# A change to a kernel

A Trainium2 kernel in raw Bass. Each change is traced through the code before it is run; then its result is given, and at the end why.

## The inputs

From the reference program:

~~~python
kernel_name = 'mk_gnn_preln_d2_gnn_r8_310ea3'
~~~

The reference program's inputs, by name, type and shape:

~~~text
x: float32 [6250, 64]
src: int32 [206250]
dst: int32 [206250]
L0_gnn_W1: float32 [64, 128]
L0_gnn_b1: float32 [128]
L0_gnn_W2: float32 [128, 128]
L0_gnn_b2: float32 [128]
L0_gnn_W3: float32 [128, 128]
L0_gnn_b3: float32 [128]
L0_gnn_W4: float32 [128, 64]
L0_gnn_b4: float32 [64]
L1_gnn_WM1: float32 [64, 128]
L1_gnn_bM1: float32 [128]
L1_gnn_WM2: float32 [128, 128]
L1_gnn_bM2: float32 [128]
L1_gnn_WM3: float32 [128, 64]
L1_gnn_bM3: float32 [64]
L1_gnn_WU1: float32 [128, 128]
L1_gnn_bU1: float32 [128]
L1_gnn_WU2: float32 [128, 128]
L1_gnn_bU2: float32 [128]
L1_gnn_WU3: float32 [128, 64]
L1_gnn_bU3: float32 [64]
~~~

## The kernel

This version passes the check below. Parts that the changes do not touch are left out, as marked.

~~~python
from contextlib import ExitStack
import numpy as np
import concourse.bass as bass
from concourse import mybir
ACT = mybir.ActivationFunctionType
ALU = mybir.AluOpType
AX = mybir.AxisListType
F32 = mybir.dt.float32
F16 = mybir.dt.float16
BF16 = mybir.dt.bfloat16
FP8 = mybir.dt.float8e4
I32 = mybir.dt.int32
U16 = mybir.dt.uint16
U8 = mybir.dt.uint8
N = 6250
E = 206250
NB = 49
TAIL = N - 128 * 48
EP, EC = 125, 1650
RUN = 66
NPV = EC // RUN
NG = 25
SLOT = 64
NT = 13
TILE_BYTES = NB * 512
EPS = 1e-5
HIGH_NIBBLES = -0x0F0F0F10
ORDER1 = [0, 12] + list(range(1, 12))
ORDER2 = [11, 10, 12] + list(range(10))
ORDER3 = [9, 8, 7, 6, 5, 4, 3, 2, 1, 0, 12, 10, 11]
def tile_groups(t):
    return [24] if t == 12 else [2 * t, 2 * t + 1]
def tile_windows(t):
    return 53 if t == 12 else 256
def tile_blocks(t):
    return [(48, 0, TAIL)] if t == 12 else [(4 * t + j, 128 * j, 128) for j in range(4)]
def group_pairs(g):
    return 53 if g == 24 else 128
def rsqrt_steps(V, y, v, t, tok):
    a = V.do(lambda e: e.tensor_scalar(t.bitcast(I32), v.bitcast(I32), 1, None, op0=ALU.logical_shift_right), tok[0])
    yield
    a = V.do(lambda e: e.tensor_scalar(y.bitcast(I32), t.bitcast(I32), -1.0, float(0x5F3759DF), op0=ALU.mult,
                                       op1=ALU.add), a)
    yield
    for _ in range(3):
        a = V.do(lambda e: e.tensor_tensor(t, y, y, op=ALU.mult), a)
        yield
        a = V.do(lambda e: e.scalar_tensor_tensor(t, t, -0.5, v, op0=ALU.mult, op1=ALU.mult), a)
        yield
        a = V.do(lambda e: e.scalar_tensor_tensor(y, t, 1.5, y, op0=ALU.add, op1=ALU.mult), a)
        yield
    tok[0] = a
class Queue:
    def __init__(self, sem):
        self.sem = sem
        self.n = 0
        self.items = []
        self.seen = {}
    def wait(self, *tokens):
        for tok in tokens:
            if tok is None or tok[1] == 0:
                continue
            sem, v = tok
            if self.seen.get(id(sem), 0) < v:
                self.seen[id(sem)] = v
                self.items.append((None, sem, v))
    def do(self, f, *tokens, inc=True):
        self.wait(*tokens)
        if inc:
            self.n += 1
        self.items.append((f, self.sem if inc else None, 1))
        return (self.sem, self.n)
    def dma(self, f, line, *tokens):
        self.wait(*tokens)
        line.n += 16
        self.items.append((f, line.sem, 16))
        return (line.sem, line.n)
    def play(self, e):
        for f, sem, v in self.items:
            if f is None:
                e.wait_ge(sem, v)
            elif sem is None:
                f(e)
            else:
                f(e).then_inc(sem, v)
class Line:
    def __init__(self, sem):
        self.sem = sem
        self.n = 0
def general_path(nc, sem, at, d, ps, ID):
    NBLK, ROWS = NB * 128, NB * 128 + 128
    internal = lambda name, f, rows=NBLK: nc.dram_tensor(name, (rows, f), F32, kind="Internal").ap()
    xD, hD, h1D, x2D, h2D, yD, oD = (internal("g_" + n, f) for n, f in (
        ("x", 64), ("h", 64), ("h1", 128), ("x2", 64), ("h2", 64), ("y", 64), ("o", 64)))
    agg = [internal("g_agg1", 64, ROWS), internal("g_agg2", 128, ROWS), internal("g_agg3", 64, ROWS)]
    cur = [16512]
    def new(name, shape, dt=F32):
        o = cur[0]
        cur[0] += (int(np.prod(shape[1:])) * mybir.dt.size(dt) + 31) // 32 * 32
        return at("g_" + name, o, shape, dt)
    SI = new("src", [EP, EC], I32)
    DI = new("dst", [EP, EC], I32)
    DF = new("dstf", [EP, EC])
    ZERO = new("zero", [128, 50 * 128])
    W = {}
    for n, shape in (("W1", [64, 128]), ("W2", [128, 128]), ("W3", [128, 128]), ("W4", [128, 64]), ("WM1", [64, 128]),
                     ("WM2", [128, 128]), ("WM3", [128, 64]), ("WU1", [128, 128]), ("WU2", [128, 128]), ("WU3", [128, 64])):
        W[n] = new(n, shape)
    ROW = {n: new("r" + n, [128, f]) for n, f in (("b2", 128), ("b4", 64), ("bM3", 64), ("bU3", 64))}
    COL = {n: new("c" + n, [128, 1]) for n in ("b1", "b3", "bM1", "bM2", "bU1", "bU2")}
    LT = new("lower", [128, 128])
    DUMP = new("dump", [128, 1])
    IT = new("it", [128, 129], I32)
    SC = new("sc", [128, 1], I32)
    DC = new("dc", [128, 1])
    DB = new("db", [128, 128])
    EQ = new("eq", [128, 128])
    EL = new("el", [128, 128])
    ND = new("nd", [128, 4])
    TI = new("ti", [128, 1], I32)
    GV = new("gv", [128, 128])
    CV = new("cv", [128, 128])
    T1 = new("t1", [128, 128])
    T2 = new("t2", [128, 128])
    T3 = new("t3", [128, 128])
    T4 = new("t4", [128, 128])
    T5 = new("t5", [128, 128])
    SM = new("sm", [128, 16])
    assert cur[0] <= 16512 + 179968
    aside = sem("g_aside")
    programs = {n: [] for n in ("sync", "gpsimd", "vector", "scalar", "tensor")}
    before = [None]
    no = [0]
    def section(count, steps):
        no[0] += 1
        sems = {}
        total = {}
        lines = []
        for eng, f, inc in steps:
            key = eng if inc == 16 else "compute"
            if key not in sems:
                sems[key] = sem(f"g{no[0]}_{key}")
                total[key] = 0
            total[key] += inc
            lines.append([eng, f, inc, key, total[key]])
        start = before[0]
        for name in programs:
            mine = [k for k, l in enumerate(lines) if l[0] == name]
            if mine:
                programs[name].append((count, mine, lines, sems, total, start))
        key = lines[-1][3]
        before[0] = (sems[key], count * total[key] + int(count > 1))
    def play(name, e):
        for count, mine, lines, sems, total, start in programs[name]:
            if start is not None:
                e.wait_ge(*start)
            lk = lines[-1][3]
            first = {key: int(count > 1 and key == lk) for key in sems}
            if first[lk] and mine[0] == 0:
                e.sem_inc(sems[lk])
            def body(i):
                for k in mine:
                    eng, f, inc, key, _ = lines[k]
                    if k > 0:
                        pk, done = lines[k - 1][3], lines[k - 1][4]
                        e.wait_ge(sems[pk], i * total[pk] + (done + first[pk]))
                        if eng == "gpsimd" and inc == 16:
                            e.sem_inc(aside)
                    elif count > 1:
                        e.wait_ge(sems[lk], i * total[lk] + 1)
                    f(e, i).then_inc(sems[key], inc)
            if count == 1:
                body(0)
            else:
                with e.Fori(0, count) as i:
                    body(i)
        e.wait_ge(*before[0])
    sp = lambda dst_ap, src_ap: ("sync", lambda e, i: e.dma_start(dst_ap, src_ap), 16)
    ve = lambda f: ("vector", f, 1)
    ac = lambda f: ("scalar", f, 1)
    te = lambda f: ("tensor", f, 1)
    po = lambda f: ("gpsimd", f, 1)
    steps = [("vector", lambda e, i: e.memset(ZERO[:, :], 0.0), 1),
             sp(SI[:, :], d["src"].rearrange("(p c) -> p c", c=EC)), sp(DI[:, :], d["dst"].rearrange("(p c) -> p c", c=EC)),
             sp(xD[0:N, :], d["x"])]
    steps += [sp(W[n][:, :], d[n]) for n in W]
    steps += [sp(ROW[n][:, :], d[n].unsqueeze(0).to_broadcast([128, ROW[n].shape[1]])) for n in ROW]
    steps += [sp(COL[n][:, :], d[n].unsqueeze(1)) for n in COL]
    steps += [sp(xD[N:NBLK, :], ZERO[0:NBLK - N, 0:64])]
    for a, f in zip(agg, (64, 128, 64)):
        steps.append(sp(a.rearrange("(p c) f -> p (c f)", c=50), ZERO[:, 0:50 * f]))
    steps += [
        ve(lambda e, i: e.tensor_copy(DF[:, :], DI[:, :])),
        po(lambda e, i: e.iota(IT[:, 0:128], pattern=[[1, 128]], base=0, channel_multiplier=-1)),
        po(lambda e, i: e.iota(IT[:, 128:129], pattern=[[1, 1]], base=NBLK, channel_multiplier=1)),
        ve(lambda e, i: e.tensor_scalar(LT[:, :], IT[:, 0:128], 0.0, None, op0=ALU.is_lt)),
        ve(lambda e, i: e.tensor_copy(DUMP[:, :], IT[:, 128:129])),
    ]
    section(1, steps)
    def norm(v, o):
        w, y, t = SM[:, 8:9], SM[:, 9:10], SM[:, 10:11]
        return [
            ve(lambda e, i: e.bn_stats(SM[:, 0:6], v)),
            ve(lambda e, i: e.tensor_tensor(SM[:, 6:7], SM[:, 1:2], SM[:, 4:5], op=ALU.add)),
            ve(lambda e, i: e.tensor_tensor(SM[:, 7:8], SM[:, 1:2], SM[:, 4:5], op=ALU.subtract)),
# ... lines 206 to 221 left out
    def layer(o, w, v, b, f=128):
        return [te(lambda e, i: e.matmul(ps[0:128, 0, 0:128], w, v, start=True, stop=True)),
                ac(lambda e, i: e.activation(o, ps[0:128, 0, 0:128], ACT.Relu, bias=b))]
    def last_layer(o, w, v, row, f):
        return [te(lambda e, i: e.matmul(ps[:, 1, 0:f], v, w, start=True, stop=True)),
                ve(lambda e, i: e.tensor_tensor(o, ps[:, 1, 0:f], row, op=ALU.add))]
    def turn(o, v, f):
        return [te(lambda e, i: e.matmul(ps[0:f, 2, 0:128], v, ID[:, :], start=True, stop=True)),
                ac(lambda e, i: e.activation(o, ps[0:f, 2, 0:128], ACT.Copy))]
# ... lines 231 to 285 left out
def build_gnn(nc, x, src, dst, W1, b1, W2, b2, W3, b3, W4, b4,
              WM1, bM1, WM2, bM2, WM3, bM3, WU1, bU1, WU2, bU2, WU3, bU3, out, dbg=None):
    ctx = ExitStack()
    sem = lambda name: ctx.enter_context(nc.semaphore(name))
    top = [16512]
    def region(nbytes):
        at = top[0]
        top[0] += (nbytes + 31) // 32 * 32
        assert top[0] <= 229344, top[0]
        return at
    def at(name, offset, shape, dt):
        return nc.alloc_sbuf_tensor_at(name, shape, dt, offset=offset)
    def new(name, shape, dt):
        size = int(np.prod(shape[1:])) * mybir.dt.size(dt)
        return at(name, region(size), shape, dt)
    def area(start, size):
        cur = [start]
        def take(name, shape, dt):
            o = cur[0]
            cur[0] += (int(np.prod(shape[1:])) * mybir.dt.size(dt) + 31) // 32 * 32
            assert cur[0] <= start + size, (name, cur[0] - start, size)
            return at(name, o, shape, dt)
        return take
# ... lines 309 to 314 left out
    OHB = [at(f"ohb{i}", rOH + i * 46080, [128, 256, 32], I32) for i in range(2)]
    OHA = [at(f"oha{i}", rOH + i * 46080 + 32768, [128, 256, 13], I32) for i in range(2)]
# ... lines 317 to 319 left out
    XR = later("xr", [128, NB, 64], F32)
    HH = later("hh", [128, 4, 128], F16)
    SC3 = {n: later(f"{n}3", [128, 128], F32) for n in ("wa", "wb", "wc", "sr", "sv")}
    SC3.update({n: later(f"{n}3", [128, 128], I32) for n in ("se", "si")})
    AV = {}
# ... lines 325 to 329 left out
    def counts(i, t):
        return AV[i, t == 12]
    def a8(i, t):
        return counts(i, t)[:].rearrange("p a w -> p (a w)").bitcast(FP8).rearrange("p (a n) -> p a n", a=NB)
    def flat_tile(i, t):
        return counts(i, t)[:].rearrange("p a w -> p (a w)").bitcast(U8)
    early = area(rOH + 46080, 46080)
    DSTS = early("dsts", [EP, EC], I32)
    SRCS = early("srcs", [EP, EC], I32)
    TAB = early("tab", [EP, EC, 2], I32)
    TMP = early("tabtmp", [EP, EC], I32)
    TMP2 = early("tabtmp2", [EP, EC], I32)
    early = area(rA[0], TILE_BYTES)
    LOW = early("low", [EP, NPV, 256], BF16)
    GCUM = early("gcum", [EP, NPV, NG], BF16)
    GONE = early("gone", [EP, NPV, NG], BF16)
    IOT = early("iot", [128, 256], BF16)
    GIO = early("gio", [128, NG], F32)
    GII = early("gii", [128, NG], I32)
    PU = early("pu", [EP, NPV], I32)
    PG = early("pg", [EP, NPV], I32)
    PUF = early("puf", [EP, NPV], F32)
    PGF = early("pgf", [EP, NPV], F32)
    early = area(rA[1], TILE_BYTES)
    X0 = early("x0", [128, NB, 64], F32)
    HF = early("hf", [128, NB, 64], F32)
    ID = new("ident", [128, 128], F32)
    IDB = new("identb", [128, 128], BF16)
    IDH = new("identh", [128, 128], F16)
# ... lines 359 to 367 left out
    WUT = at("wut", rWUH, [128, 128], F32)
    WUH, WUL = (at("wu1" + n, rWUH + o, [128, 128], F16) for n, o in (("h", 0), ("l", 256)))
    WUZ = new("wuz", [128, 128], F32)
# ... lines 371 to 376 left out
    COLS = new("cols", [128, 16], F32)
    DF = new("df", [128, NG, 2], F32)
    D16 = new("d16", [128, NG, 2], I32)
    IDX = new("idx", [128, NG, 2], I32)
    BASE = new("base", [128, NG, 2], F32)
    PTR = new("ptr", [128, NG, 2], I32)
    PTF = new("ptf", [128, 4], F32)
    CNT = new("cnt", [128, 4], F32)
    VAL = new("val", [128, NT], F32)
    BIA = new("bia", [128, 512], BF16)
    ONB = new("onb", [128, 128], BF16)
    ST = new("st", [128, NB, 6], F32)
    LN = new("ln", [128, 6, NB], F32)
    FLG = new("flg", [128, 8], F32)
    FLI = new("fli", [1, 1], I32)
    ONE = new("one", [128, 1], F32)
    VT2 = new("vt2", [128, 49], F32)
    rZ = region(3 * 2048)
    ZT, RT, VT = (at(n, rZ + 2048 * i, [128, 512], F32) for i, n in enumerate(("zt", "rt", "vt")))
    early = area(rZ, 3 * 2048)
    SC = {n: early(f"{n}1", [128, 128], F32) for n in ("wa", "wb", "wc")}
    SC.update({n: early(f"{n}1", [128, 128], I32) for n in ("se", "si")})
    SC["sr"] = early("sr1", [128, 128], F32)
    BP = [early(f"bp{i}", [128, 128], BF16) for i in range(3)]
    UCA = new("uca", [128, 8], F32)
    early = area(rZ + 2 * 2048, 2048)
    SV = SC["sv"] = early("sv", [128, 128], F32)
# ... lines 404 to 406 left out
    RB = [gat(f"rb{i}", [128, 4, RUN], I32) for i in range(2)]
    REC = [gat(f"rec{i}", [128, 4, SLOT, 2], I32) for i in range(2)]
    FX = gat("fx", [128, 256], I32)
    FB = gat("fb", [128, 256], I32)
    FK = gat("fk", [128, 256], BF16)
    TF = [gat(f"tf{i}", [128, 4, 256], BF16) for i in range(2)]
    RM = gat("rm", [128, 4, RUN], BF16)
    gat = area(rG, gsize)
    ACC = gat("acc", [128, 1568], I32)
    rQ1 = rG + 6272
    Q1 = gat("q1", [128, 512], F32)
    OT = [gat(f"ot{i}", [128, 4, 64], F32) for i in range(2)]
    HN = gat("hn", [128, 4, 64], F32)
    ps = ctx.enter_context(nc.psum_tensor("ps", [128, 8, 512], F32))
    psb = lambda: ps[:, 6, :].bitcast(BF16).rearrange("p (k w) -> p k w", k=4)
    tabD = nc.dram_tensor("tabD", (E, 2), I32, kind="Internal").ap()
    AD = nc.dram_tensor("AD", (NT, 128, TILE_BYTES), U8, kind="Internal").ap()
    S = Queue(sem("sp"))
    P = Queue(sem("pool"))
    V = Queue(sem("dve"))
    A = Queue(sem("act"))
    T = Queue(sem("pe"))
    line = lambda name: Line(sem("d_" + name))
    def pool(f, *tokens):
        return P.do(f, (P.sem, P.n), *tokens)
    bc = lambda ap, shape: ap.to_broadcast(shape)
    ld = {}
    def load(q, name, dst_ap, src_ap, *tok):
        ld[name] = q.dma(lambda e: e.dma_start(dst_ap, src_ap), line(name), *tok)
# ... lines 436 to 443 left out
    CI = {n: i for i, n in enumerate(["b1", "b3", "bM1", "bM2", "bU1", "bU2"])}
# ... lines 445 to 447 left out
    PHALF = COLS[:, 6:7]
    S3C = COLS[:, 7:8]
    S2C = COLS[:, 8:9]
    UC = COLS[:, 9:10]
    C520 = COLS[0:64, 10:11]
    C8 = COLS[0:64, 11:12]
    SIXTEEN = COLS[:, 12:13]
    EXPECT = COLS[:, 13:14]
    M1C = COLS[:, 14:15]
    U1C = COLS[:, 15:16]
    load(S, "b2", B2R[:, :], bc(b2.unsqueeze(0), [128, 128]))
    load(S, "w3", W3S[:, :], W3)
    load(S, "w4", W4T[:, :], W4)
    load(S, "b4", B4R[:, :], bc(b4.unsqueeze(0), [128, 64]))
# ... lines 462 to 473 left out
    IOTI = RT[:, 0:256].bitcast(I32)
# ... lines 475 to 479 left out
    IDI = VT[:, 0:128].bitcast(I32)
# ... lines 481 to 484 left out
    DFI = VT[:, 128:178].bitcast(I32)
# ... lines 486 to 509 left out
    C = ps[:, 7, 0:50].rearrange("p (r g) -> p r g", r=2)
# ... lines 511 to 529 left out
        t_tabD.append(S.dma(lambda e, c=c: e.dma_start(tabP[:, 2 * c.start:2 * c.stop],
                                                       TAB[:, c, :].rearrange("p c w -> p (c w)")), line(f"tab{ch}"), t_tab))
# ... lines 532 to 541 left out
    def gather_runs(s):
        t = ORDER1[s]
        toks = []
        for q, g in enumerate(tile_groups(t)):
            n = group_pairs(g)
            for r in range(2):
                c = 2 * q + r
                toks.append(P.dma(lambda e, c=c, g=g, r=r, n=n: e.indirect_dma_start(
                    RB[s % 2][0:n, c, :], None, dstR,
                    bass.IndirectOffsetOnAxis(ap=IDX[:].rearrange("p g r -> p (g r)")[0:n, 2 * g + r:2 * g + r + 1], axis=0)),
                    l_rb[s % 2][c], t_idx, t_rm.get(s - 2)))
        t_r[s] = toks
    def refine(s):
        t = ORDER1[s]
        gs = tile_groups(t)
        n, g0, m = group_pairs(gs[0]), gs[0], 2 * len(gs)
        flat = lambda b: b[:].rearrange("p g r -> p (g r)")[0:n, 2 * g0:2 * g0 + m]
        t_rm[s] = V.do(lambda e: e.tensor_tensor(RM[0:n, 0:m, :], RB[s % 2][0:n, 0:m, :],
                                                 bc(flat(DF).unsqueeze(2), [n, m, RUN]), op=ALU.is_lt),
                       *t_r[s], t_df)
        a = V.do(lambda e: e.tensor_reduce(CNT[0:n, 0:m], RM[0:n, 0:m, :], axis=AX.X, op=ALU.add), t_rm[s])
        a = V.do(lambda e: e.tensor_tensor(PTF[0:n, 0:m], CNT[0:n, 0:m], flat(BASE), op=ALU.add), a, t_base)
        t_ptr[s] = V.do(lambda e: e.tensor_scalar(flat(PTR), PTF[0:n, 0:m], float(E - SLOT), None, op0=ALU.min), a)
    def gather_edges(s):
        t = ORDER1[s]
        toks = []
        for q, g in enumerate(tile_groups(t)):
            n = group_pairs(g)
            for r in range(2):
                c = 2 * q + r
                toks.append(P.dma(lambda e, c=c, g=g, r=r, n=n: e.indirect_dma_start(
                    REC[s % 2][0:n, c].rearrange("p k w -> p (k w)"), None, tabD,
                    bass.IndirectOffsetOnAxis(ap=PTR[:].rearrange("p g r -> p (g r)")[0:n, 2 * g + r:2 * g + r + 1], axis=0)),
                    l_rec[s % 2][c], t_ptr[s], *t_tabD, t_tr.get(s - 2)))
        t_k[s] = toks
    def fields(s):
        t = ORDER1[s]
        gs = tile_groups(t)
        n, g0, m = group_pairs(gs[0]), gs[0], 2 * len(gs)
        w0 = REC[s % 2][0:n, 0:m, :, 0]
        d16 = bc(D16[:].rearrange("p g r -> p (g r)")[0:n, 2 * g0:2 * g0 + m].unsqueeze(2), [n, m, SLOT])
        cut = lambda b: b[0:n, 0:64 * m].rearrange("p (c k) -> p c k", k=SLOT)
        a = t_fx[s] = V.do(lambda e: e.scalar_tensor_tensor(cut(FX), w0, 9, d16, op0=ALU.logical_shift_right,
                                                  op1=ALU.bitwise_xor), *t_k[s], t_d16, t_fld.get(s - 1))
        t_fb[s] = V.do(lambda e: e.tensor_scalar(cut(FB), w0, 124, 0x4000, op0=ALU.bitwise_and, op1=ALU.bitwise_or),
                       t_tr.get(s - 1))
    def high_digit(s):
        t = ORDER1[s]
        n, m = group_pairs(tile_groups(t)[0]), 2 * len(tile_groups(t))
        t_fld[s] = A.do(lambda e: e.activation(FK[0:n, 0:64 * m], FX[0:n, 0:64 * m], ACT.Relu, bias=SIXTEEN[0:n, :],
                                               scale=-1.0, accum_out=VAL[0:n, t:t + 1]), t_fx[s], t_tr.get(s - 1), t_cst)
# ... lines 593 to 606 left out
    def take_fields(s):
        w = tile_windows(ORDER1[s])
        A.do(lambda e: e.activation(TF[s % 2][:, 0:2, 0:w], psb()[:, 0:2, 0:w], ACT.Copy), t_tr[s], t_oh.get(s - 2))
        yield
        t_tf[s] = t_tf["bank6"] = A.do(lambda e: e.activation(TF[s % 2][:, 2:4, 0:w], psb()[:, 2:4, 0:w], ACT.Copy,
                                                              scale=PHALF), t_cst)
# ... lines 613 to 625 left out
    def units(t):
        w = tile_windows(t)
        u = []
        for a in range(0, w, 20):
            n = min(20, w - a)
            u.append((a, [n // 2, n // 2] if n % 2 == 0 else [min(10, n), n - min(10, n)]))
        return u
    t_bk = {}
# ... lines 634 to 636 left out
    def build_unit(s, u):
# ... lines 638 to 651 left out
        buf = counts(s % 2, t)
        A.wait(tok, t_c, tk.get("h1") if s else None)
        if ns[0] == ns[1]:
            n = ns[0]
            t_bk[pair] = A.do(lambda e: e.activation(
                buf[:, :, a:a + 2 * n].rearrange("p a (h w) -> p h w a", h=2),
                ps[:, 2 * pair:2 * pair + 2, 0:49 * n].rearrange("p h (w a) -> p h w a", a=NB), ACT.Copy))
        else:
            o = a
            for h, n in enumerate(ns):
# ... lines 662 to 669 left out
    def spill(s):
        t = ORDER1[s]
        nb = NB * 2 * tile_windows(t)
        pieces = 4 if s + 3 < NT else 1
        for k in range(pieces):
            c = slice(nb * k // pieces, nb * (k + 1) // pieces)
            t_spill[t] = S.dma(lambda e, c=c: e.dma_start(AD[t, :, c], flat_tile(s % 2, t)[:, c]), l_spill[s % 2],
                               t_ev[s], t_spill.get(t))
    tk = {}
    nLN = lambda i: LN[:, i, :]
    def norm_stats(blocks):
        for a in blocks:
            tk["st"] = V.do(lambda e, a=a: e.bn_stats(ST[:, a, :], X0[:, a, :]), ld["x"], ld["xt"])
# ... lines 683 to 699 left out
    def norm_apply():
        for a0 in range(0, NB, 7):
            for a in range(a0, a0 + 7):
                t_hf = A.do(lambda e, a=a: e.activation(HF[:, a, :], X0[:, a, :], ACT.Relu, bias=LN[:, 5, a:a + 1],
                                                        scale=LN[:, 4, a:a + 1]), tk["ln"])
            t_hi = A.do(lambda e, a0=a0: e.activation(H1[:, a0:a0 + 7, 0:64], HF[:, a0:a0 + 7, :], ACT.Copy), t_hf)
            if a0 < 42:
                yield
        tk["h1"] = pool(lambda e: e.tensor_tensor(H1[:, :, 64:128], HF[:, :, :], H1[:, :, 0:64], op=ALU.subtract), t_hi)
    tk["w1s"] = A.do(lambda e: e.activation(W1S[:, :], W1S[:, :], ACT.Copy, scale=0.125), ld["w1"], ld["w1b"])
    def absolute(dst_ap, src_ap, *tok):
        return V.do(lambda e: e.tensor_scalar(dst_ap.bitcast(I32), src_ap.bitcast(I32), 0x7FFFFFFF, None,
                                              op0=ALU.bitwise_and), *tok)
# ... lines 713 to 726 left out
    def weight_steps():
        WA, WB, WC, SR = (SC[n] for n in ("wa", "wb", "wc", "sr"))
# ... lines 729 to 760 left out
    def weight_steps2():
        WA, WB, WC, SR, SV3 = (SC3[n] for n in ("wa", "wb", "wc", "sr", "sv"))
        pw = ps[:, 3, :]
        b = V.do(lambda e: e.tensor_tensor(WB[:, :], SV[:, :], ID[:, :], op=ALU.mult), t_id, t_ev[NT - 1])
        yield
        b = V.do(lambda e: e.tensor_reduce(S2C, WB[:, :], axis=AX.X, op=ALU.add), b)
        yield
        V.do(lambda e: e.tensor_scalar(W3S[:, :], W3S[:, :], S2C, None, op0=ALU.mult), b, ld["w3"])
        yield
        a = absolute(WA[:, :], WM1T[:, :], ld["wm1"], ld["wm1b"])
# ... lines 771 to 831 left out
    def weight_steps3():
        WA, WB, SR = (SC3[n] for n in ("wa", "wb", "sr"))
        a = absolute(WA[:, :], WUT[:, :], ld["wuh"], ld["wuhb"])
        yield
        a = absolute(WB[:, :], WUZ[:, :], ld["wuz"], ld["wuzb"])
        yield
        yield from halves(WUT, WUH, WUL, U1C, [WA[0:64, :], WB[:, :]], a)
        a = V.do(lambda e: e.tensor_scalar(WUZ[:, :], WUZ[:, :], S3C, 4096.0, op0=ALU.mult, op1=ALU.mult), tk["wts"])
        yield
        tk["wu1"] = V.do(lambda e: e.tensor_tensor(WUZ[:, :], WUZ[:, :], SR[:, :], op=ALU.mult), a)
# ... lines 842 to 844 left out
    def agg1(s):
        t = ORDER1[s]
        n = 2 * tile_windows(t)
        v = a8(s % 2, t)
        z = ps[:, 4 + s % 2, 0:n]
        steps = []
        for i in range(NB):
            steps.append(lambda i=i: T.do(lambda e: e.matmul(z, H1[:, i, :], v[:, i, :], start=(i == 0), stop=False),
                                          t_ev[s], t_zt.get(s - 2), tk["w2s"] if s else None, tk["h1"], t_idh, inc=False))
        def self_term(blk, c0, m, last):
            tok = T.do(lambda e: e.matmul(ps[:, 4 + s % 2, c0:c0 + m], H1[:, blk, :], IDH[:, 0:m], start=False, stop=last), inc=last)
            if last:
                t_agg[s] = tok
        bl = tile_blocks(t)
        for k, (blk, c0, m) in enumerate(bl):
            steps.append(lambda blk=blk, c0=c0, m=m, last=(k == len(bl) - 1): self_term(blk, c0, m, last))
        return steps
    def mlp1_take(s):
        n = 2 * tile_windows(ORDER1[s])
        t_zt[s] = A.do(lambda e: e.activation(ZT[:, 0:n], ps[:, 4 + s % 2, 0:n], ACT.Copy), t_agg[s], t_mlp_v.get(("w1", s - 1)),
                        tk["w2s"])
    def mlp1_a(s):
        n = 2 * tile_windows(ORDER1[s])
        t_mlp_v["w1", s] = T.do(lambda e: e.matmul(ps[:, 6, 0:n], W1S[:, :], ZT[:, 0:n], start=True, stop=True),
                                t_zt[s], tk["w1s"], t_tf.get("bank6"), tk["w2s"])
        t_mlp_v["bank6"] = t_mlp_v["r", s] = A.do(lambda e: e.activation(RT[:, 0:n], ps[:, 6, 0:n], ACT.Relu, bias=col("b1")),
                               t_mlp_v["w1", s], t_mlp_v.get(("w2", s - 1)), ld["b1"])
    def mlp1_b(s):
        t = ORDER1[s]
        bl = tile_blocks(t)
        m, w = bl[0][2], 128 * len(bl)
        T.do(lambda e: e.matmul(ps[0:m, 7, 0:w], ONB[:, 0:m], BIA[:, 0:w], start=True, stop=False),
             t_mlp_v.get(("lo", s - 1)), tk["w2s"], t_onb, t_idx, inc=False)
        for k, (blk, c0, _) in enumerate(bl):
            tok = T.do(lambda e, c0=c0, last=(k == len(bl) - 1): e.matmul(
                ps[0:m, 7, c0:c0 + 128], RT[:, c0:c0 + m], W2S[:, :], start=False, stop=last), t_mlp_v["r", s])
        t_mlp_v["w2", s] = tok
        b0, nb = bl[0][0], len(bl)
        v3 = ps[0:m, 7, 0:w].rearrange("p (b f) -> p b f", f=128)
        t_mlp_v["hi", s] = A.do(lambda e: e.activation(H2[0:m, b0:b0 + nb, 0:128], v3, ACT.Relu), t_mlp_v["w2", s])
    def mlp1_lo(s):
        t = ORDER1[s]
        bl = tile_blocks(t)
        m, nb, b0 = bl[0][2], len(bl), bl[0][0]
        v3 = ps[0:m, 7, 0:128 * nb].rearrange("p (b f) -> p b f", f=128)
        t_h2[t] = t_mlp_v["lo", s] = V.do(lambda e: e.scalar_tensor_tensor(
            H2[0:m, b0:b0 + nb, 128:256], v3, 0.0, H2[0:m, b0:b0 + nb, 0:128],
            op0=ALU.max, op1=ALU.subtract), t_mlp_v["hi", s])
    l_a = [line(f"a{i}") for i in range(4)]
    l_ot = [line("ot0"), line("ot1")]
    t_ld, t_z2, t_or, m2, t_h3, t_h2t = {}, {}, {}, {}, {}, {}
    spans = lambda t: (tile_blocks(t)[0][0], len(tile_blocks(t)), tile_blocks(t)[0][2])
    def reload(order, i, key, *tokens):
        t = order[i]
        nb = NB * 2 * tile_windows(t)
        t_ld[key, i] = S.dma(lambda e: e.dma_start(flat_tile(i % 4 if key == 2 else buf3(i), t), AD[t, :, 0:nb]),
                             l_a[i % 4 if key == 2 else buf3(i)], t_spill[t], *tokens)
    def buf3(i):
        return (12 - i) % 4 if i < 4 else (12 - i % 4) % 4
    def agg2(i):
        t = ORDER2[i]
        n = 2 * tile_windows(t)
        v = a8(i % 4, t)
        z = ps[:, i % 2, 0:n]
        steps = []
        order = [48] + list(range(48))
        for k, blk in enumerate(order):
            for half in range(2):
                steps.append(lambda k=k, blk=blk, half=half: T.do(
                    lambda e: e.matmul(z, H2[:, blk, 128 * half:128 * half + 128], v[:, blk, :],
                                       start=(k == 0 and half == 0), stop=False),
                    t_ld.get((2, i)), m2.get(("zt", i - 2)), t_h2[12 if blk == 48 else blk // 4], t_ev[NT - 1], inc=False))
        def self_term(blk, c0, m, half, last):
            tok = T.do(lambda e: e.matmul(ps[:, i % 2, c0:c0 + m], H2[:, blk, 128 * half:128 * half + 128], IDH[:, 0:m],
                                          start=False, stop=last), inc=last)
            if last:
                t_z2[i] = tok
        bl = tile_blocks(t)
        for k, (blk, c0, m) in enumerate(bl):
            for half in range(2):
                steps.append(lambda blk=blk, c0=c0, m=m, half=half, last=(k == len(bl) - 1 and half == 1):
                             self_term(blk, c0, m, half, last))
        return steps
    def check_tile(i):
        t = ORDER2[i]
        flat = counts(i % 4, t)[:].rearrange("p a w -> p (a w)")
        if t == 12:
            parts = [(ACC[:, :].bitcast(U16)[:, 0:NB * 53], flat)]
        else:
            parts = [(ACC[:, :], flat.bitcast(I32)[:, 1568 * k:1568 * k + 1568]) for k in range(4)]
        for acc, part in parts:
            yield
            t_or[i] = t_or["last"] = V.do(lambda e, acc=acc, part=part: e.tensor_tensor(acc, acc, part, op=ALU.bitwise_or),
                                          t_or["last"], t_ld.get((2, i)), t_ev[NT - 1])
    def z_take(m_, bank, i, t, agg_tok):
        n = 2 * tile_windows(t)
        m_["zt", i] = A.do(lambda e: e.activation(ZT[:, 0:n], ps[:, bank, 0:n], ACT.Copy), agg_tok, m_.get(("a", i - 1)))
    def chain2(i):
        t = ORDER2[i]
        n = 2 * tile_windows(t)
        b0, nb, m = spans(t)
        bl = tile_blocks(t)
        cols = slice(128 * b0, 128 * b0 + n)
        b64 = lambda bank: ps[0:m, bank, 0:64 * nb].rearrange("p (b f) -> p b f", f=64)
        z_take(m2, i % 2, i, t, t_z2[i])
        yield
        m2["a", i] = T.do(lambda e: e.matmul(ps[:, 6, 0:n], W3S[:, :], ZT[:, 0:n], start=True, stop=True),
                          m2["zt", i], tk["wts"], m2.get(("v3", i - 1)))
        r = A.do(lambda e: e.activation(RT[:, 0:n], ps[:, 6, 0:n], ACT.Relu, bias=col("b3")),
                 m2["a", i], ld["b3"], m2.get(("e", i - 1)))
        yield
        for k, (blk, c0, mm) in enumerate(bl):
            b = T.do(lambda e, k=k, c0=c0: e.matmul(ps[0:m, 7, 64 * k:64 * k + 64], RT[:, c0:c0 + m], W4T[:, :],
                                                    start=True, stop=True), r, ld["w4"], m2.get(("q2", i - 1)))
        x2 = V.do(lambda e: e.tensor_tensor(XR[0:m, b0:b0 + nb, :], b64(7), XR[0:m, b0:b0 + nb, :], op=ALU.add),
                  b, tk["xr"])
        for k in range(nb):
            st = V.do(lambda e, k=k: e.bn_stats(ST[0:m, b0 + k, :], XR[0:m, b0 + k, :]), x2)
        sl = slice(b0, b0 + nb)
        L = lambda j: LN[0:m, j, sl]
        V.do(lambda e: e.tensor_tensor(L(0), ST[0:m, sl, 1], ST[0:m, sl, 4], op=ALU.add), st)
        d = V.do(lambda e: e.tensor_tensor(L(1), ST[0:m, sl, 1], ST[0:m, sl, 4], op=ALU.subtract))
        q = V.do(lambda e: e.tensor_tensor(L(2), ST[0:m, sl, 2], ST[0:m, sl, 5], op=ALU.add))
        d = V.do(lambda e: e.scalar_tensor_tensor(L(1), L(1), 0.25, L(1), op0=ALU.mult, op1=ALU.mult), d)
        q = V.do(lambda e: e.scalar_tensor_tensor(L(2), L(2), 1.0 / 64, L(1), op0=ALU.mult, op1=ALU.add), d, q)
        q = V.do(lambda e: e.tensor_scalar(L(2), L(2), EPS, None, op0=ALU.add), q)
        box = [q]
        for _ in rsqrt_steps(V, L(3), L(2), L(1), box):
            pass
        q = box[0]
        yield
        q = V.do(lambda e: e.tensor_scalar(L(4), L(3), 4096.0, None, op0=ALU.mult), q)
        q = V.do(lambda e: e.scalar_tensor_tensor(L(5), L(0), -0.5, L(4), op0=ALU.mult, op1=ALU.mult), q)
        for k in range(nb):
            h = A.do(lambda e, k=k: e.activation(HN[0:m, k, :], XR[0:m, b0 + k, :], ACT.Relu,
                                                 bias=LN[0:m, 5, b0 + k:b0 + k + 1], scale=LN[0:m, 4, b0 + k:b0 + k + 1]),
                     q, m2.get(("tr", i - 1)))
        hi = A.do(lambda e: e.activation(HH[0:m, 0:nb, 0:64], HN[0:m, 0:nb, :], ACT.Copy), h)
        lo = V.do(lambda e: e.tensor_tensor(HH[0:m, 0:nb, 64:128], HN[0:m, 0:nb, :], HH[0:m, 0:nb, 0:64],
                                            op=ALU.subtract), hi)
        yield
        for k, (blk, c0, mm) in enumerate(bl):
            m2["tr", i] = T.do(lambda e, k=k, c0=c0: e.matmul(ps[:, 5, c0:c0 + m], HH[0:m, k, :], IDH[0:m, 0:m],
                                                              start=True, stop=True), lo, m2.get(("h2t", i - 1)))
        t_h2t[t] = m2["h2t", i] = A.do(lambda e: e.activation(H2T[:, cols], ps[:, 5, 0:n], ACT.Copy, scale=512.0), m2["tr", i])
        t_xb[t] = pool(lambda e: e.tensor_tensor(XR[0:m, b0:b0 + nb, :], XR[0:m, b0:b0 + nb, :],
                                                 bc(BU3R[0:m, :].unsqueeze(1), [m, nb, 64]), op=ALU.add), h, ld["bu3"])
        yield
        T.do(lambda e: e.matmul(ps[:, 6, 0:n], WM1H[:, :], H2T[:, cols], start=True, stop=False),
             m2["h2t", i], tk["wts"], r, inc=False)
        c = T.do(lambda e: e.matmul(ps[:, 6, 0:n], WM1L[:, :], H2T[:, cols], start=False, stop=True))
        c = A.do(lambda e: e.activation(Q1[:, 0:n], ps[:, 6, 0:n], ACT.Relu, bias=col("bM1"), scale=M1C), c, ld["bM1"])
        yield
        d = T.do(lambda e: e.matmul(ps[:, 7, 0:n], WM2T[:, :], Q1[:, 0:n], start=True, stop=True), c, ld["wm2"], x2)
        m2["q2", i] = A.do(lambda e: e.activation(RT[:, 0:n], ps[:, 7, 0:n], ACT.Relu, bias=col("bM2")), d, b, ld["bM2"])
        yield
        for k, (blk, c0, mm) in enumerate(bl):
            m2["e", i] = T.do(lambda e, k=k, c0=c0: e.matmul(ps[0:m, 6, 64 * k:64 * k + 64], RT[:, c0:c0 + m], WM3S[:, :],
                                                             start=True, stop=True), m2["q2", i], c, tk["wts"])
        v3 = VT[0:m, 0:64 * nb].rearrange("p (b f) -> p b f", f=64)
        m2["v3", i] = V.do(lambda e: e.tensor_tensor(v3, b64(6), bc(BM3R[0:m, :].unsqueeze(1), [m, nb, 64]), op=ALU.add),
                           m2["e", i], m2.get(("lo", i - 1)))
        hi = A.do(lambda e: e.activation(H3[0:m, sl, 0:64], v3, ACT.Copy), m2["v3", i], t_h3z)
        yield
        m2["lo", i] = V.do(lambda e: e.tensor_tensor(H3[0:m, sl, 64:128], v3, H3[0:m, sl, 0:64], op=ALU.subtract), hi)
        t_h3[t] = m2["lo", i]
    m3, t_z3, t_out = {}, {}, {}
    def agg3(i):
        t = ORDER3[i]
        n = 2 * tile_windows(t)
        v = a8(buf3(i), t)
        z = ps[:, (i + 1) % 4, 0:n]
        steps = []
        order = [4 * tt + j for tt in ORDER2 if tt != 12 for j in range(4)]
        order.insert(8, 48)
        def one(k, blk):
            tok = T.do(lambda e: e.matmul(z, H3[:, blk, :], v[:, blk, :], start=(k == 0), stop=(k == NB - 1)),
                       t_ld.get((3, i)), m3.get(("zt", i - 4)), t_h3[12 if blk == 48 else blk // 4], m2["zt", NT - 1],
                       inc=(k == NB - 1))
            if k == NB - 1:
                t_z3[i] = tok
        for k, blk in enumerate(order):
            steps.append(lambda k=k, blk=blk: one(k, blk))
        return steps
    def chain3(i):
        t = ORDER3[i]
        n = 2 * tile_windows(t)
        b0, nb, m = spans(t)
        bl = tile_blocks(t)
        cols = slice(128 * b0, 128 * b0 + n)
        z_take(m3, (i + 1) % 4, i, t, t_z3[i])
        yield
        T.do(lambda e: e.matmul(ps[:, 6, 0:n], WUH[:, :], H2T[:, cols], start=True, stop=False),
             t_h2t[t], tk["wu1"], m3.get(("o", i - 1)), m2["v3", NT - 1], inc=False)
        T.do(lambda e: e.matmul(ps[:, 6, 0:n], WUL[:, :], H2T[:, cols], start=False, stop=False), inc=False)
        m3["a", i] = T.do(lambda e: e.matmul(ps[:, 6, 0:n], WUZ[:, :], ZT[:, 0:n], start=False, stop=True),
                          m3["zt", i])
        r = A.do(lambda e: e.activation(RT[:, 0:n], ps[:, 6, 0:n], ACT.Relu, bias=col("bU1"), scale=U1C),
                 m3["a", i], ld["bU1"], m3.get(("b", i - 1)), m2["e", NT - 1])
        yield
        m3["b", i] = T.do(lambda e: e.matmul(ps[:, 7, 0:n], WU2T[:, :], RT[:, 0:n], start=True, stop=True),
                          r, ld["wu2"], m3.get(("q", i - 1)), m2["q2", NT - 1])
        m3["q", i] = A.do(lambda e: e.activation(Q1[:, 0:n], ps[:, 7, 0:n], ACT.Relu, bias=col("bU2")),
                          m3["b", i], ld["bU2"], m3.get(("c", i - 1)))
        yield
        for k, (blk, c0, mm) in enumerate(bl):
            m3["c", i] = T.do(lambda e, k=k, c0=c0: e.matmul(ps[0:m, 6, 64 * k:64 * k + 64], Q1[:, c0:c0 + m], WU3T[:, :],
                                                             start=True, stop=True), m3["q", i], ld["wu3"])
        m3["o", i] = V.do(lambda e: e.tensor_tensor(
            OT[i % 2][0:m, 0:nb, :], ps[0:m, 6, 0:64 * nb].rearrange("p (b f) -> p b f", f=64), XR[0:m, b0:b0 + nb, :],
            op=ALU.add), m3["c", i], t_xb[t], t_out.get(i - 2))
        rows = out[128 * b0:128 * b0 + n, :]
        t_out[i] = S.dma(lambda e: e.dma_start(rows.rearrange("(b p) f -> p b f", p=m), OT[i % 2][0:m, 0:nb, :]),
                         l_ot[i % 2], m3["o", i])
    t_xb = {}
    def take(gen, n):
        for _ in range(n):
            next(gen, None)
    gather_runs(0)
    norm_stats(range(28))
    refine(0)
    gather_edges(0)
    gather_runs(1)
    norm_stats(range(28, NB))
    for _ in norm_steps():
        pass
    fields(0)
    high_digit(0)
    transposes(0)
    for _ in take_fields(0):
        pass
    refine(1)
    gather_edges(1)
    gather_runs(2)
    weights = weight_steps()
    apply = norm_apply()
    take(apply, 2)
    oh = onehots(0)
    take(oh, 12)
    fields(1)
    high_digit(1)
    transposes(1)
    for _ in take_fields(1):
        pass
    take(oh, 12)
    refine(2)
    gather_edges(2)
    gather_runs(3)
    take(apply, 6)
    take(oh, 26)
    L = NT - 1
    w2 = iter(())
    for s in range(NT + 1):
        if s == NT:
            load(S, "xr", XR[:, 0:48, :], x[0:6144, :].rearrange("(a p) f -> p a f", p=128), t_bld[L], t_bld[L - 1])
            load(S, "xrt", XR[0:TAIL, 48, :], x[6144:N, :])
            reload(ORDER2, 2, 2)
            reload(ORDER2, 3, 2)
            pool(lambda e: e.tensor_tensor(XR[:, 0:48, :], XR[:, 0:48, :], bc(B4R[:, :].unsqueeze(1), [128, 48, 64]),
                                           op=ALU.add), ld["xr"], ld["b4"])
            tk["xr"] = pool(lambda e: e.tensor_tensor(XR[0:TAIL, 48, :], XR[0:TAIL, 48, :], B4R[0:TAIL, :], op=ALU.add), ld["xrt"])
            t_or["last"] = V.do(lambda e: e.memset(ACC[:, :], 0), t_tr[L])
            w2 = weight_steps2()
        agg = agg1(s - 1) if s >= 1 else []
        nu = len(units(ORDER1[s])) if s < NT else 0
        oh = onehots(s + 1) if s + 1 < NT else iter(())
        tfs = iter(())
        done = 0
        for u in range(13):
            if u < nu:
                build_unit(s, u)
            if u == 0 and s >= 2:
                mlp1_take(s - 2)
            while done < len(agg) * (u + 1) // 13:
                agg[done]()
                done += 1
            if s >= 2:
                if u == 2:
                    mlp1_a(s - 2)
                if u == 5:
                    mlp1_b(s - 2)
                if u == 8:
                    mlp1_lo(s - 2)
            if s + 2 < NT:
                if u == 2 and s + 3 < NT:
                    refine(s + 3)
                    gather_edges(s + 3)
                    if s + 4 < NT:
                        gather_runs(s + 4)
                if u == 6:
                    fields(s + 2)
                if u == 7:
                    high_digit(s + 2)
                if u == 9:
                    transposes(s + 2)
                    tfs = take_fields(s + 2)
                if u >= 9:
                    take(tfs, 1)
            if s == NT and u >= 1:
                take(w2, 4)
            for _ in range(4):
                take(oh, 1)
                if s == 1:
                    take(weights, 1)
        if s < NT:
            spill(s)
        if 1 <= s < NT:
            A.wait(t_agg[s - 1], t_spill[ORDER1[s - 1]])
    for _ in w2:
        pass
    mlp1_take(NT - 1)
    t_h3z = pool(lambda e: e.memset(H3[96:128, 48, :], 0.0), t_agg[L])
    def sweep(nsteps, agg, parts):
        for p in range(nsteps):
            for f in parts.get(p, ()):
                f()
            agg[p]()
    for i in range(NT):
        agg = agg2(i)
        n = len(agg)
        parts = {}
        def put(frac, f):
            parts.setdefault(min(n - 1, int(frac * n)), []).append(f)
        if i == 0:
            put(0.05, lambda: mlp1_a(L))
            put(0.2, lambda: mlp1_b(L))
            put(0.25, lambda: mlp1_lo(L))
        elif ORDER2[i] == 12:
            ch = chain2(i - 1)
            for fr in (0.0, 0.5):
                put(fr, lambda ch=ch: next(ch, None))
        elif ORDER2[i - 1] == 12:
            for fr in (0.0, 0.15, 0.25, 0.32, 0.38, 0.46, 0.54):
                put(fr, lambda ch=ch: next(ch, None))
            ch2 = chain2(i - 1)
            for fr in (0.3, 0.5, 0.58, 0.68, 0.76, 0.82, 0.87, 0.92, 0.98):
                put(fr, lambda ch2=ch2: next(ch2, None))
        else:
            ch = chain2(i - 1)
            for fr in (0.0, 0.07, 0.14, 0.36, 0.52, 0.60, 0.68, 0.78, 0.90):
                put(fr, lambda ch=ch: next(ch, None))
        if i == 5:
            w3 = weight_steps3()
            for k in range(27):
                put(0.2 + k * 0.7 / 27, lambda: next(w3, None))
        orc = check_tile(i)
        for fr in (0.0, 0.01, 0.07, 0.58, 0.68):
            put(fr, lambda orc=orc: next(orc, None))
        sweep(n, agg, parts)
        for _ in orc:
            pass
        if i + 4 < NT:
            reload(ORDER2, i + 4, 2, t_z2[i], t_or[i])
    def verdict():
        w = 1568
        a = t_or["last"]
        while w > 49:
            w //= 2
            a = V.do(lambda e, w=w: e.tensor_tensor(ACC[:, 0:w], ACC[:, 0:w], ACC[:, w:2 * w], op=ALU.bitwise_or), a)
        yield
        a = V.do(lambda e: e.tensor_scalar(ACC[:, 0:49], ACC[:, 0:49], HIGH_NIBBLES, None, op0=ALU.bitwise_and), a)
        b = V.do(lambda e: e.tensor_reduce(FLG[:, 0:1], VAL[:, :], axis=AX.X, op=ALU.add))
        V.do(lambda e: e.tensor_tensor(FLG[:, 0:1], FLG[:, 0:1], EXPECT, op=ALU.add), b, t_exp)
        yield
        a = V.do(lambda e: e.tensor_scalar(VT2[:, :], ACC[:, 0:49], 0.0, None, op0=ALU.not_equal), a)
        yield
        a = V.do(lambda e: e.tensor_reduce(FLG[:, 1:2], VT2[:, :], axis=AX.X, op=ALU.add), a)
        a = T.do(lambda e: e.matmul(ps[0:1, 4, 0:2], ONE[:, :], FLG[:, 0:2], start=True, stop=True), a, t_cst)
        yield
        a = V.do(lambda e: e.tensor_scalar(FLG[0:1, 2:3], ps[0:1, 4, 0:1], 16.0 * E, None, op0=ALU.not_equal), a)
        verdict.tok = V.do(lambda e: e.tensor_tensor(FLI[0:1, 0:1], ps[0:1, 4, 1:2], FLG[0:1, 2:3], op=ALU.add), a)
    judge = verdict()
    for i in range(NT):
        agg = agg3(i)
        parts = {}
        if i == 0:
            first = agg
            continue
        if i == 1:
            agg = first[:-4] + agg[:-4] + first[-4:] + agg[-4:]
        n = len(agg)
        def put(frac, f):
            parts.setdefault(min(n - 1, int(frac * n)), []).append(f)
        if i == 1:
            ch = chain2(NT - 1)
            for fr in (0.0, 0.07, 0.14, 0.34, 0.50, 0.58, 0.66, 0.74, 0.82):
                put(fr, lambda ch=ch: next(ch, None))
        else:
            if i == 2:
                ch = chain3(0)
                for fr in (0.0, 0.1, 0.25, 0.4):
                    put(fr, lambda ch=ch: next(ch, None))
            ch = chain3(i - 1)
            for fr in (0.0, 0.15, 0.45, 0.7) if i > 2 else (0.45, 0.55, 0.7, 0.85):
                put(fr, lambda ch=ch: next(ch, None))
            if i > 2:
                put(0.8, lambda: next(judge, None))
        sweep(n, agg, parts)
        for k in (0, 1) if i == 1 else (i,):
            if k + 4 < NT:
                reload(ORDER3, k + 4, 3, t_z3[k], t_or["last"])
    for _ in chain3(NT - 1):
        pass
    for i in range(NT - 2, NT):
        S.wait(t_out[i])
    t_flag = verdict.tok
    S.wait(t_flag)
    if dbg is not None:
        for name, ap_fn, toks in (("H2", lambda: H2[:].rearrange("p a f -> p (a f)"), []),
                                  ("VAL", lambda: VAL[:, :], [t_fld[L]]),
                                  ("ACC", lambda: ACC[:, :], [t_or["last"]])):
            if name in dbg:
                S.wait(S.dma(lambda e, name=name, ap_fn=ap_fn: e.dma_start(dbg[name], ap_fn()), line("dbg" + name), *toks))
    for t, tok in t_spill.items():
        S.wait(tok)
    for q in (P, V, A, T):
        q.wait(t_flag)
    G = general_path(nc, sem, at, dict(
        x=x, src=src, dst=dst, W1=W1, b1=b1, W2=W2, b2=b2, W3=W3, b3=b3, W4=W4, b4=b4, WM1=WM1, bM1=bM1, WM2=WM2,
        bM2=bM2, WM3=WM3, bM3=bM3, WU1=WU1, bU1=bU1, WU2=WU2, bU2=bU2, WU3=WU3, bU3=bU3, out=out),
        ps, ID)
    def run(name, q, e):
        q.play(e)
        bad = e.alloc_register(f"bad_{name}")
        e.reg_load(bad, FLI[0:1, 0:1])
        with e.If_ne(bad, 0):
            G(name, e)
    with nc.Block() as block:
        @block.sync
        def _(e):
            run("sync", S, e)
        @block.gpsimd
        def _(e):
            run("gpsimd", P, e)
        @block.vector
        def _(e):
            run("vector", V, e)
        @block.scalar
        def _(e):
            run("scalar", A, e)
        @block.tensor
        def _(e):
            run("tensor", T, e)
    ctx.close()
_INS = ['x', 'src', 'dst',
        'L0_gnn_W1', 'L0_gnn_b1', 'L0_gnn_W2', 'L0_gnn_b2', 'L0_gnn_W3', 'L0_gnn_b3', 'L0_gnn_W4', 'L0_gnn_b4',
        'L1_gnn_WM1', 'L1_gnn_bM1', 'L1_gnn_WM2', 'L1_gnn_bM2', 'L1_gnn_WM3', 'L1_gnn_bM3',
        'L1_gnn_WU1', 'L1_gnn_bU1', 'L1_gnn_WU2', 'L1_gnn_bU2', 'L1_gnn_WU3', 'L1_gnn_bU3']
_OUTS = [((6250, 64), 'float32')]
def kernel(**inputs):
    import numpy as _np
    import concourse.bacc as _bacc
    from concourse import mybir as _mybir
    from concourse.bass_utils import run_bass_kernel_spmd as _run
    nc = _bacc.Bacc("TRN2", target_bir_lowering=False, num_devices=1)
    arrays, args = {}, []
    for name in _INS:
        a = _np.ascontiguousarray(inputs[name])
        arrays[f"in_{name}_dram"] = a
        args.append(nc.dram_tensor(f"in_{name}_dram", a.shape, _mybir.dt.from_np(a.dtype), kind="ExternalInput").ap())
    for i, (shape, dtype) in enumerate(_OUTS):
        dt = _mybir.dt.from_np(_np.dtype(dtype))
        args.append(nc.dram_tensor(f"out_{i}_dram", shape, dt, kind="ExternalOutput").ap())
    build_gnn(nc, *args)
    r = _run(nc, [arrays], core_ids=[0])
    got = tuple(r.results[0][f"out_{i}_dram"] for i in range(len(_OUTS)))
    return got[0]
~~~

## The check

Each version is built for the chip and then run in the instruction-level simulator with its race detector on. The run must end, and the outputs must be finite and agree with the reference within bounds. A version can fail by a data race, a semaphore race, a deadlock, NaN or inf, wrong values, a read of memory that it has not written, or a refusal by the build. The simulator fills memory that was never written with NaN and refuses most reads of bytes that still belong to an earlier tile.

## Change 1, to the kernel above

~~~diff
--- before.py
+++ after.py
@@ -27,7 +27,7 @@
 HIGH_NIBBLES = -0x0F0F0F10
 ORDER1 = [0, 12] + list(range(1, 12))
 ORDER2 = [11, 10, 12] + list(range(10))
-ORDER3 = [9, 8, 7, 6, 5, 4, 3, 2, 1, 0, 12, 10, 11]
+ORDER3 = [9, 8, 7, 6, 5, 4, 3, 2, 1, 0, 10, 11, 12]
 def tile_groups(t):
     return [24] if t == 12 else [2 * t, 2 * t + 1]
 def tile_windows(t):
@@ -1019,7 +1019,8 @@
         order.insert(8, 48)
         def one(k, blk):
             tok = T.do(lambda e: e.matmul(z, H3[:, blk, :], v[:, blk, :], start=(k == 0), stop=(k == NB - 1)),
-                       t_ld.get((3, i)), m3.get(("zt", i - 4)), t_h3[12 if blk == 48 else blk // 4], m2["zt", NT - 1],
+                       t_ld.get((3, i)), m3.get(("zt", i - 4)), t_h3[12 if blk == 48 else blk // 4],
+                       m2["zt", NT - 1 if i >= 3 else NT - 2],
                        inc=(k == NB - 1))
             if k == NB - 1:
                 t_z3[i] = tok
@@ -1174,19 +1175,20 @@
             for fr in (0.0, 0.5):
                 put(fr, lambda ch=ch: next(ch, None))
         elif ORDER2[i - 1] == 12:
-            for fr in (0.0, 0.15, 0.25, 0.32, 0.38, 0.46, 0.54):
+            for fr in (0.0, 0.24, 0.38, 0.43, 0.48, 0.53, 0.58):
                 put(fr, lambda ch=ch: next(ch, None))
             ch2 = chain2(i - 1)
-            for fr in (0.3, 0.5, 0.58, 0.68, 0.76, 0.82, 0.87, 0.92, 0.98):
+            for fr in (0.35, 0.6, 0.66, 0.82, 0.88, 0.91, 0.94, 0.97, 0.99):
                 put(fr, lambda ch2=ch2: next(ch2, None))
         else:
             ch = chain2(i - 1)
             for fr in (0.0, 0.07, 0.14, 0.36, 0.52, 0.60, 0.68, 0.78, 0.90):
                 put(fr, lambda ch=ch: next(ch, None))
-        if i == 5:
+        if i == 4:
             w3 = weight_steps3()
-            for k in range(27):
-                put(0.2 + k * 0.7 / 27, lambda: next(w3, None))
+        if i >= 4:
+            for fr in (0.22, 0.26, 0.42, 0.46, 0.50):
+                put(fr, lambda: next(w3, None))
         orc = check_tile(i)
         for fr in (0.0, 0.01, 0.07, 0.58, 0.68):
             put(fr, lambda orc=orc: next(orc, None))
~~~

### Trace

1. The diff, in order.
   - `ORDER3`: tile 12 moves from index 10 to index 12, tile 10 to index 10, tile 11 to index 11. It touches count buffers through `buf3`, z banks, the `OT` slots and `AV[i, True]`.
   - `agg3.one`: for i = 0, 1, 2 the PE waits on `m2["zt", 11]` instead of `m2["zt", 12]`. Banks 1, 2 and 3.
   - Sweep i = 3 of `agg2`: new fractions for `chain2(1)` (last seven steps) and `chain2(2)` (nine). Banks 5, 6, 7, 0, and `ZT`, `RT`, `VT`, `HN`, `HH`.
   - `weight_steps3`: created at i = 4 rather than 5, with five `next` calls per sweep for i = 4..12 instead of 27 in one sweep. `WUT/WUH/WUL`, `WUZ`, `U1C` and SC3 scratch.

2. ORDER3 against the buffers left resident. `buf3(0..3)` = 0, 3, 2, 1. `agg2(12)`, (11), (10), (9) used i % 4 = 0, 3, 2, 1 with tiles 9, 8, 7, 6. `ORDER3[0:4]` is still 9, 8, 7, 6, so the four tiles read without a reload match.

3. The moved tiles. Index 10 is in buffer (12-2)%4 = 2 (tile 10), index 11 in buffer 1 (tile 11), index 12 in buffer 0 (tile 12). Does the reload of index 12 overwrite live bytes? It is issued at k = 8 with `t_z3[8]`, the last PE reader of buffer 0 (index 8), and `t_or["last"]`, the last DVE reader. It waits `t_spill[12]` and loads 49*106 bytes through `flat_tile(0, 12)`; `agg3(12)` waits `t_ld[3,12]`. All writes are ordered.

4. Does `AV[0, True]` exist? Tile 12 previously sat in buffer 1 (`ORDER1[1]`), buffer 2 (`ORDER2[2]`) and buffer 2 (old index 10). Buffer 0 with the narrow shape is new. The lines that fill `AV` are left out, so the key cannot be confirmed. The table is indexed by both buffer and shape, and a 49*53 two-byte view fits inside a 25088-byte tile. This remains an uncertainty, not a finding.

5. Tile 12 in the last place. `agg3(12)` writes bank 13%4 = 1, columns 0:106, after `m3["zt", 8]`, whose bank was (8+1)%4 = 1. `chain3(12)` has b0 = 48, nb = 1, m = 106, cols 6144:6250. It writes `OT[0]`, waiting `t_out.get(10)`; the rows are 6144:6250. The final `S.wait(t_out[i])` covers 11 and 12, and 12 waited through `t_out[10]` for slot 0. `t_xb[12]` and `t_h2t[12]` were set in `chain2(2)`. Output is complete.

6. The relaxed wait for i = 0. Bank 1 was last written by `agg2(11)` (11%2 = 1) and read by A in `z_take` of `chain2(11)`, whose token is `m2["zt", 11]`. That is exactly the new wait. The pending A read of `chain2(12)` is on bank 0. The Trainium skill's PSUM page makes the hazard bank × quadrant, so bank 1 written beside bank 0 read does not collide.

7. i = 1 goes to bank 2. Its printed earlier users are the `build_unit` pairs; `agg2` has already waited `t_ev[NT-1]`. i = 2 goes to bank 3, which `weight_steps2` uses as `pw`; `chain2` waits `tk["wts"]` on the PE. Moreover `agg3(2)` is queued in sweep 2, after `chain2(12)`'s PE wait on `m2["zt", 12]` in sweep 1, so the old wait is already behind it. i = 3 hits bank 0 and keeps the `NT - 1` token. Could `weight_steps3` leave a bank 2 or 3 reader? The inside of `halves` is left out, but the PE waits DVE and ACT tokens of `chain2(11)` that come after all of its instructions on those queues.

8. Data side of the same wait. `agg3(0)` and `agg3(1)` place their last four blocks (tile 9) after 45+45 steps. n = 98; `chain2(12)`'s ninth `next` is at int(0.82*98) = 80, and `first[-4:]` starts at 90. `t_h3[9]` is looked up lazily, hence present and waited. Tiles 0..8, 10, 11 and block 48 have `t_h3` from sweeps ending before. The tail rows of block 48 are zeroed by `t_h3z`, which the ACT write of `H3` waits for. Nothing in `H3` relied on `zt` 12.

9. New fractions in sweep i = 3, n = 98+8 = 106. `chain2(1)` stages 3..9 land at 0, 25, 40, 45, 50, 56, 61; `chain2(2)` stages 1..9 at 37, 63, 69, 86, 93, 96, 99, 102, 104. Tokens fetched with `.get` must exist:
   - stage 1 (37) needs `("a",1)`, set in sweep 2;
   - stage 2 (63) needs `("v3",1)` and `("e",1)`, set at 56;
   - stage 3 (69) needs `("q2",1)`, set at 50;
   - stage 4 (86) needs `("tr",1)`, and stage 5 (93) `("h2t",1)`, both set at 40;
   - stage 8 (102) needs `("lo",1)`, set at 61.
   All are present, so no wait degrades to None.

10. Does `chain2(2)` finish before `chain2(3)` starts? Its ninth call is at 104 < 106, and `chain2(3)` begins in sweep 4. `agg2(4)` needs `("zt",2)`, set at 37 in sweep 3. `agg2(3)` uses bank 1 and needs `("zt",1)`, set in sweep 2. Accumulation pairs on bank 6 (`WM1H` then `WM1L`) sit in one stage, so no other group can open between them.

11. `weight_steps3`. Five calls over nine sweeps is 45 >= 27, the old number of calls, exhausted by sweep 9 at the latest, so `tk["wu1"]` exists for `chain3(0)`. Could its DVE writes to `WA` and `WB` precede readers from `weight_steps2`? That generator is drained before the sweeps, and by sweep 4 the DVE has waited for PE tokens of `chain2(0..2)`, issued after the PE waited `tk["wts"]`. Loads are awaited through `ld["wuh"]`, `ld["wuz"]` and their pairs. The scratch is not shared by printed `chain2` lines. The hidden body was already interleaved with one whole `chain2`; spreading it adds other DVE work between steps, while tokens `a` carry across yields. The final `WUZ` product waits its predecessor, and `chain3` waits `tk["wu1"]`.

12. Deadlock? Every wait takes a token of an item queued earlier in build order, so that order is itself a valid execution order for all five queues. `FLI`'s token and `judge` (ten calls, at least five needed) are untouched.

13. Weighing. No printed line gives a race, stale value or missing token. The riskiest new access is `agg3(0)` writing bank 1 before `zt` 12, closed by `m2["zt", NT - 1 if i >= 3 else NT - 2]`. The residual doubt is the unseen `AV[0, True]` and the body of `halves`. The forecast is a pass.

Verdict before the run: it passes the check (chance of passing: 84 in 100).

### Result

The version passed the check.

## Why change 1 passed

A near version failed with a data race:

~~~text
PsumBankConflict: PSUM bank conflict (core 0): Activation READ(ps) and the earlier PE WRITE(ps) both use PSUM bank 6, partitions 0-31, and nothing orders them: the earlier instruction is PE instruction #4460 and engine Activation is only synchronized with PE instructions through #4456.
Prior Instruction I-9220 :  PE Matmult out=[dt.float32@ps_set+3072:[[4096, 128], [1, 106]]] in=[dt.float32@zt_130_set:[[512, 128], [1, 106]], dt.float32@w3s_96_set:[[128, 128], [1, 128]]] start_tensor_calc=True stop_tensor_calc=True tile_size=(128, 128) tile_position=(0, 0)  update:S[pe]++1
[cut]
~~~

From that version to this one:

~~~diff
--- before.py
+++ after.py
@@ -1176,8 +1176,8 @@
                 put(fr, lambda ch=ch: next(ch, None))
         elif ORDER2[i - 1] == 12:
-            for fr in (0.0, 0.26, 0.42, 0.48, 0.54, 0.60, 0.66):
+            for fr in (0.0, 0.24, 0.38, 0.43, 0.48, 0.53, 0.58):
                 put(fr, lambda ch=ch: next(ch, None))
             ch2 = chain2(i - 1)
-            for fr in (0.35, 0.5, 0.57, 0.72, 0.79, 0.84, 0.88, 0.93, 0.98):
+            for fr in (0.35, 0.6, 0.66, 0.82, 0.88, 0.91, 0.94, 0.97, 0.99):
                 put(fr, lambda ch2=ch2: next(ch2, None))
         else:
~~~

The easiest place to break is sweep i = 3 of `agg2`, with 98 + 8 = 106 steps, where `chain2(1)` and `chain2(2)` overlap on PSUM bank 6. The second stage of `chain2(2)` writes bank 6 with `W3S`. Its guard, `m2.get(("v3", i - 1))`, is read when the stage is queued, so a key not yet set gives None and no wait.

In the passing version the stage that sets `("v3", 1)` runs at int(0.53*106) = 56 and the `W3S` matmul at int(0.6*106) = 63, so the wait exists.

In the near version `("v3", 1)` comes at int(0.60*106) = 63, but the `W3S` matmul at int(0.5*106) = 53. The `WM1L` matmul is queued at int(0.48*106) = 50, and three `agg2` steps (50, 51, 52) lie between. That fits the message: Activation is synchronized through PE #4456 (likely `WM1L`), and #4460 is the printed `w3s` matmul with 106 columns, tile 12's width. The Activation read is likely the one into `Q1`, which waits only for `c` and the load token `ld["bM1"]`.

The missing wait comes from the code. The rule that two engines may not touch one bank and quadrant at once comes from the Trainium skill's PSUM page, and the message applies it.

On a chip. No chip run of this version is shown, and a pass in the simulator leaves that open.

The trace in hindsight. The forecast was right. Step 9 decided it: it lists `("v3",1)` "set at 56" before stage 2 at 63, exactly the order that the near version breaks. Recounted, its positions 0, 25, 40, 45, 50, 56, 61 and 37, 63, 69, 86, 93, 96, 99, 102, 104 all hold. Step 13 named `agg3(0)` on bank 1 as the riskiest access; that one is closed by `m2["zt", 11]`, though the near run points to bank 6. Step 4 rested on left-out lines for `AV[0, True]`, and steps 7 and 11 on the left-out `halves`; the pass settles these doubts for the simulator.

To carry over. When the queueing positions of two overlapping pipeline stages are moved, turn each fraction into a step number and check that every `.get` token guarding a shared PSUM bank is set before the stage that looks it up; a missing key silently removes the wait.
